# A change to a kernel

A Trainium2 kernel in raw Bass. Each change is traced through the code before it is run; then its result is given, and at the end why.

## The inputs

From the reference program:

~~~python
kernel_name = 'mk_sandwich_d1_jaxref_r8_8ca1ba'
_drawn_inputs = setup_inputs
def setup_inputs(seed: int=0):
    np.random.seed(seed)
    _w = jnp.asarray
    def _L0_attn_setup():
        import jax, jax.numpy as jnp
        import numpy as np
        key = jax.random.key(seed)
        k1, k2, k3, k4 = jax.random.split(key, 4)
        B, S, D_in, D_state, D_out = (8, 256, 128, 128, 128)
        x = jax.random.normal(k1, (B, S, D_in), dtype=jnp.float32)
        A = jax.random.uniform(k2, (D_state,), dtype=jnp.float32) * 0.1
        B_w = jax.random.uniform(k3, (D_state, D_in), dtype=jnp.float32, minval=-0.01, maxval=0.01)
        bound = 1.0 / np.sqrt(D_state)
        kw, kb = jax.random.split(k4)
        Wo = jax.random.uniform(kw, (D_out, D_state), dtype=jnp.float32, minval=-bound, maxval=bound)
        bo = jax.random.uniform(kb, (D_out,), dtype=jnp.float32, minval=-bound, maxval=bound)
        return {'x': x, 'A': A, 'B_w': B_w, 'Wo': Wo, 'bo': bo}
    _L0_attn_in = _L0_attn_setup()
    def _L0_ffn_setup():
        import jax, jax.numpy as jnp
        import numpy as np
        B, S, H = (2, 256, 128)
        E, I, K = (8, 512, 2)
        def _moe_forward(x, gate_w, wg, wu, wd):
            b, s, h = x.shape
            x_flat = x.reshape(-1, h)
            logits = x_flat @ gate_w.T
            top_v, top_i = jax.lax.top_k(logits, K)
            probs = jax.nn.softmax(top_v.astype(jnp.float32), axis=-1).astype(logits.dtype)
            one_hot = jax.nn.one_hot(top_i, E, dtype=probs.dtype)
            combine = jnp.einsum('tk,tke->et', probs, one_hot)
            def body(acc, ws):
                wge, wue, wde, we = ws
                hidden = jax.nn.silu(x_flat @ wge.T) * (x_flat @ wue.T)
                return (acc + we[:, None] * (hidden @ wde.T), None)
            out, _ = jax.lax.scan(body, jnp.zeros_like(x_flat), (wg, wu, wd, combine))
            return out.reshape(b, s, h)
        key = jax.random.key(seed)
        ks = jax.random.split(key, 5)
        scale_h = 1.0 / np.sqrt(H)
        scale_i = 1.0 / np.sqrt(I)
        x = jax.random.normal(ks[0], (B, S, H), dtype=jnp.float32)
        gate_w = jax.random.normal(ks[1], (E, H), dtype=jnp.float32) * scale_h
        wg = jax.random.normal(ks[2], (E, I, H), dtype=jnp.float32) * scale_h
        wu = jax.random.normal(ks[3], (E, I, H), dtype=jnp.float32) * scale_h
        wd = jax.random.normal(ks[4], (E, H, I), dtype=jnp.float32) * scale_i
        return {'x': x, 'gate_w': gate_w, 'wg': wg, 'wu': wu, 'wd': wd}
    _L0_ffn_in = _L0_ffn_setup()
    _d = {'L0_attn_x': _L0_attn_in['x'], 'L0_attn_A': _L0_attn_in['A'], 'L0_attn_B_w': _L0_attn_in['B_w'], 'L0_attn_Wo': _L0_attn_in['Wo'], 'L0_attn_bo': _L0_attn_in['bo'], 'L0_ffn_gate_w': _L0_ffn_in['gate_w'], 'L0_ffn_wg': _L0_ffn_in['wg'], 'L0_ffn_wu': _L0_ffn_in['wu'], 'L0_ffn_wd': _L0_ffn_in['wd']}
    _x0 = _d['L0_attn_x']
    _d['L0_attn_x'] = jax.random.normal(jax.random.fold_in(jax.random.key(seed), 1), (32, 256, 128), dtype=_x0.dtype)
    del _x0
    return _d
def setup_inputs(seed=0):
    import zlib
    import numpy as np
    out = dict(_drawn_inputs(seed))
    spreads = {}
    factors = {}
    for name, (base, spread) in spreads.items():
        noise = np.random.default_rng([zlib.crc32(name.encode()), seed]).standard_normal(out[name].shape)
        drawn = base * np.exp(spread * noise) if base else spread * noise
        out[name] = jnp.asarray(drawn.astype(out[name].dtype))
    for name, factor in factors.items():
        out[name] = (out[name] * factor).astype(out[name].dtype)
    return out
~~~

## The kernel

This version passes the check below. Parts that the changes do not touch are left out, as marked.

~~~python
from contextlib import ExitStack
import concourse.bass as bass
from concourse import mybir
F32 = mybir.dt.float32
F32R = mybir.dt.float32r
BF16 = mybir.dt.bfloat16
I32 = mybir.dt.int32
U32 = mybir.dt.uint32
ALU = mybir.AluOpType
ACT = mybir.ActivationFunctionType
AX = mybir.AxisListType
P = 128
EPS = 1e-5
def wait_for(eng, sem, value):
# ... lines 15 to 25 stand in the diff
        step(1, 1)
        lo = 2
    if lo < hi:
        with eng.Fori(lo // 2, hi // 2) as i:
            step(2 * i, 0)
            step(2 * i + 1, 1)
def build(nc, x, A, B_w, Wo, bo, gate_w, w_gate, w_up, w_down, out):
    NB, S, D = x.shape
    E, I, _ = w_gate.shape
    TPT = P // NB
    NT = S // TPT
    GT = 4
    NG = NT // GT
    NCH = 4
    GPC = NG // NCH
    IC = I // P
    NTOK = NT * P
# ... lines 43 to 48 stand in the diff
    x_sorted = nc.dram_tensor("x_sorted", [ROWS, D], F32, kind="Internal").ap()
    y_listed = nc.dram_tensor("y_listed", [MT * P, D], F32, kind="Internal").ap()
    ctx = ExitStack()
    with ctx:
        def sb(name, shape, dt=F32):
            return ctx.enter_context(nc.sbuf_tensor(name, shape, dt))
        def sem(name):
            return ctx.enter_context(nc.semaphore(name))
        ps = ctx.enter_context(nc.psum_tensor("ps", [P, 8, 512], F32))
        X = sb("X", [P, NT, D])
        H = sb("H", [P, NT, P])
# ... lines 60 to 64 left out
        ones_bf = sb("ones_bf", [P, P], BF16)
        ones_f = sb("ones_f", [P, P])
        below_f = sb("below_f", [E, E])
# ... lines 68 to 74 stand in the diff
        a_col = sb("a_col", [P, 1])
# ... lines 76 to 86 stand in the diff
        xeT_hi, xeT_lo = sb("xeT_hi", [P, 2, P], F32R), sb("xeT_lo", [P, 2, P], F32R)
        y_out = sb("y_out", [P, 2, D])
        xe = wstage[:, 0, :].rearrange("p (b d) -> p b d", b=XB)
        u_step = ps[:, 7, :]
        st = sb("st", [P, 2, GT, 6])
        mv = sb("mv", [P, 2, GT, 2])
        ve = sb("ve", [P, 2, GT])
        rs = sb("rs", [P, 2, GT])
# ... lines 95 to 108 left out
        pos = sb("pos", [P, 2, NT], I32)
        pos_w = sb("pos_w", [P, 2, 2, GT], I32)
        margin = sb("margin", [P, NT])
# ... lines 112 to 124 stand in the diff
        w_in = (w_in0, w_in1)
        pool_k, const_ok = sem("pool_k"), sem("const_ok")
        prep_t, prep_c = sem("prep_t"), sem("prep_c")
        w_t, w_hi_ok, w_lo_ok = sem("w_t"), sem("w_hi_ok"), sem("w_lo_ok")
        ln1_st, ln1_mv, ln1_ve, ln1_rs, ln1_x = (sem("ln1_" + n) for n in ("st", "mv", "ve", "rs", "x"))
        ln1_t, ln1_xT, bx_mm, bx_ok = sem("ln1_t"), sem("ln1_xT"), sem("bx_mm"), sem("bx_ok")
        u_ok, h_ok = sem("u_ok"), sem("h_ok")
        hs_ok, o_mm, o_st, o_mv, o_ve, o_rs, o_nm, o_n, x1_ok = (
            sem("o_" + n) for n in ("hs", "mm", "st", "mv", "ve", "rs", "nm", "n", "x1"))
        l2_st, l2_mv, l2_ve, l2_rs, l2_x, l2_t, l2_xT = (
            sem("l2_" + n) for n in ("st", "mv", "ve", "rs", "x", "t", "xT"))
# ... lines 136 to 158 stand in the diff
        def wg_parts(e):
            return [w[:, bass.ds(e * I, I)].rearrange("p (k i) -> p k i", k=IC) for w in (wg_hi, wg_lo)]
        def wu_parts(e):
            return [w[:, bass.ds(e * I, I)].rearrange("p (k i) -> p k i", k=IC) for w in (wu_hi, wu_lo)]
# ... lines 163 to 167 left out
        def _(sp):
            for c in range(NCH):
                for s in range(TPT):
                    sp.dma_start(X[s * NB:(s + 1) * NB, c * (NT // NCH):(c + 1) * (NT // NCH), :],
                                 x[:, c * (S // NCH) + s:(c + 1) * (S // NCH):TPT, :]).then_inc(x_in[c], 16)
                if c == 0:
                    sp.dma_start(small_w[:, 0, :], B_w).then_inc(small_in, 16)
                    sp.dma_start(small_w[:, 1, :], Wo).then_inc(small_in, 16)
# ... lines 176 to 181 stand in the diff
                    wait_for(sp, w_t, n - 1)
                    if which < 2:
                        src = w[bass.ds(e, 1), :, :].rearrange("a (k p) d -> p (a k) d", p=P)
                    else:
                        src = w[bass.ds(e, 1), :, :].rearrange("a d (k i) -> d (a k) i", i=P)
                    sp.dma_start(tiles4(wstage, u), src).then_inc(w_in[u], 16)
# ... lines 188 to 193 left out
            sp.wait_ge(w_t, NW)
            sp.wait_ge(tiles_ok, 1)
            sp.wait_ge(tailed, 16 * E)
            sp.wait_ge(fill_ok, 16 * E)
# ... lines 198 to 210 stand in the diff
                for b in range(XB):
                    load_rows(XB * i + b, b)
                    store_rows(XB * i + b - XB, b % 2)
            for b in range(XB):
                store_rows(MT - XB + b, b % 2)
            def store_out(g, u):
                sp.wait_ge(f_ok, g + 1)
                for s in range(TPT):
                    dst = out.rearrange("b (g t s) d -> g s b t d", t=GT, s=TPT)
                    sp.dma_start(dst[bass.ds(g, 1), s].rearrange("a b t d -> (a b) t d"),
                                 tiles4(tmp, u)[s * NB:(s + 1) * NB]).then_inc(out_ok[u], 16)
            in_pairs(sp, 0, NG, store_out)
            for u in range(2):
                sp.wait_ge(out_ok[u], 16 * TPT * NG // 2)
        @block.gpsimd
        def _(pool):
            pool.memset(ident[:], 0.0).then_inc(pool_k, 1)
            pool.memset(below[:], 0.0).then_inc(pool_k, 1)
            pool.memset(below_f[:], 0.0).then_inc(pool_k, 1)
            pool.memset(ones_bf[:], 1.0).then_inc(const_ok, 1)
# ... lines 231 to 236 stand in the diff
                               pattern=[[-1, P]], channel_multiplier=1).then_inc(const_ok, 1)
            pool.affine_select(out=below[:], in_=below[:], compare_op=ALU.is_ge, fill=1.0, base=0,
                               pattern=[[-1, P]], channel_multiplier=1).then_inc(const_ok, 1)
            pool.affine_select(out=below_f[:], in_=below_f[:], compare_op=ALU.is_ge, fill=1.0, base=0,
                               pattern=[[-1, E]], channel_multiplier=1).then_inc(const_ok, 1)
            iota = dict(allow_small_or_imprecise_dtypes=True)
            pool.iota(expert_id[:], [[0, GT], [1, E]], base=0, channel_multiplier=0, **iota).then_inc(const_ok, 1)
            pool.iota(expert_row[:], [[0, GT], [CAP, E]], base=0, channel_multiplier=0, **iota).then_inc(const_ok, 1)
            pool.iota(tile_no[:], [[1, MT]], base=0, channel_multiplier=0, **iota).then_inc(const_ok, 1)
# ... lines 246 to 252 stand in the diff
                def step(g, u):
                    pool.wait_ge(ready, g + 1)
                    pool.tensor_tensor(rs_[:, u, :], ve_[:, u, :], half[:], ALU.pow).then_inc(done, 1)
                return step
            in_pairs(pool, 0, NG, power(ve, rs, ln1_ve, ln1_rs))
            def route(g, u):
                pool.wait_ge(o_ve, g + 1)
                pool.tensor_tensor(rs[:, u, :], ve[:, u, :], half[:], ALU.pow).then_inc(o_rs, 1)
                pool.wait_ge(o_n, GT * g + GT)
                pool.tensor_tensor(X[:, bass.ds(GT * g, GT), :], X[:, bass.ds(GT * g, GT), :],
                                   tiles4(tmp, u), ALU.add).then_inc(x1_ok, 1)
# ... lines 264 to 266 left out
                pool.tensor_copy(pos[:, :, bass.ds(GT * g, GT)], pos_w[:, u, :, :]).then_inc(pos_kept, 1)
                for k in range(GT):
                    for c in range(2):
                        pool.indirect_dma_start(
                            out=x_sorted, out_offset=bass.IndirectOffsetOnAxis(
                                ap=pos_w[:, u, c, k:k + 1], axis=0),
                            in_=xh2[:, u, k * P:(k + 1) * P], in_offset=None,
                            bounds_check=ROWS - 1, oob_is_err=False).then_inc(scat[u], 16)
            in_pairs(pool, 0, NG, route)
            pool.wait_ge(tail_ok, 1)
            for e in range(E):
# ... lines 278 to 306 stand in the diff
            pe.transpose(ps[:, 0, 2 * P:2 * P + E], gate_in[:], ident[0:E, 0:E]).then_inc(prep_t, 1)
            pe.wait_ge(prep_c, 4)
            def bx_group(g, u):
# ... lines 310 to 316 left out
                pe.matmul(ps[:, 2 + u, :], BwT[:], tmp[:, u, :], start=True, stop=True).then_inc(bx_mm, 1)
# ... lines 318 to 329 left out
            def attend(g, u):
# ... lines 331 to 357 left out
                for k in range(GT - 1):
                    last = pe.matmul(rk[:, k + 1:GT, :], ones_bf[:],
                                     mem[:, u, k:k + 1, :].broadcast_to([P, GT - 1 - k, E]),
                                     start=False, stop=k == GT - 2)
                last.then_inc(rk_mm, 1)
            in_pairs(pe, 0, NG, attend)
            pe.wait_ge(ms_ok, NG)
# ... lines 365 to 376 stand in the diff
            def t_x(n, b, i):
                pe.wait_ge(xe_in[b], 16 * i + 16)
# ... lines 379 to 386 stand in the diff
                wait_for(pe, hid_ok, n - 1)
                for b, hi, lo in ((0, wg_hi, wg_lo), (2, wu_hi, wu_lo)):
                    acc = ps[:, b + u, :]
                    pe.matmul(acc, xeT_hi[:, u, :], hi[:, bass.ds(e * I, I)], start=True, stop=False)
                    pe.matmul(acc, xeT_hi[:, u, :], lo[:, bass.ds(e * I, I)], start=False, stop=False)
                    last = pe.matmul(acc, xeT_lo[:, u, :], hi[:, bass.ds(e * I, I)], start=False, stop=True)
                last.then_inc(gu_mm, 1)
# ... lines 394 to 400 left out
            def down(n, u, e):
                pe.wait_ge(hT_hi_ok, n + 1)
                pe.wait_ge(hT_lo_ok, n + 1)
                wait_for(pe, y_ok, n)
                for k in range(IC):
                    h, l = hT_hi[:, u, k * P:(k + 1) * P], hT_lo[:, u, k * P:(k + 1) * P]
                    pe.matmul(ps[:, 7, 0:2 * D], h, wd[:, bass.ds((e * IC + k) * 2 * D, 2 * D)],
                              start=k == 0, stop=False, skip_group_check=True)
# ... lines 409 to 438 stand in the diff
            act.activation(decay[:], a_col[:], ACT.Exp, scale=-1.0).then_inc(prep_c, 1)
            def bx_group(g, u):
                act.wait_ge(ln1_t, g + 1)
                wait_for(act, bx_mm, g - 1)
                act.copy(tmp[:, u, :], ps[:, u, :]).then_inc(ln1_xT, 1)
                act.wait_ge(bx_mm, g + 1)
                act.copy(H[:, bass.ds(GT * g, GT), :], tiles4(ps, 2 + u)).then_inc(bx_ok, 1)
            in_pairs(act, 0, NG, bx_group)
            for which, parts in enumerate((wg_parts, wu_parts, wd_parts)):
                def high(e, u, which=which, parts=parts):
                    act.wait_ge(w_t, which * E + e + 1)
                    act.copy(parts(e)[0], tiles4(ps, 4 + u)).then_inc(w_hi_ok, 1)
# ... lines 451 to 458 left out
            def attend(g, u):
# ... lines 460 to 464 left out
                for k in range(GT):
                    act.activation(tmp[:, u, k * P:(k + 1) * P], ps[:, 4 + u, k * P:(k + 1) * P], ACT.Identity,
                                   bias=nmr[:, u, k:k + 1], scale=rs[:, u, k:k + 1]).then_inc(o_n, 1)
# ... lines 468 to 494 left out
            with act.Fori(2, MT // 2) as i:
                for u in range(2):
                    n = 2 * i + u
                    xe_high(n, u)
                    hT_high(n - 2, u)
# ... lines 500 to 505 stand in the diff
            dve.tensor_scalar(a_col[:], a_col[:], 10.0, None, ALU.min).then_inc(prep_c, 1)
            dve.wait_ge(prep_t, 1)
            dve.tensor_copy(BwT[:], ps[:, 0, 0:P]).then_inc(prep_c, 1)
            dve.tensor_copy(WoT[:], ps[:, 0, P:2 * P]).then_inc(prep_c, 1)
            dve.tensor_copy(gateT[:], ps[:, 0, 2 * P:2 * P + E]).then_inc(prep_c, 1)
# ... lines 511 to 517 stand in the diff
                dve.tensor_scalar(ve_[:, u, :], mv_[:, u, :, 1], EPS, None, ALU.add).then_inc(s_ve, 1)
            def ln1(g, u):
                wait_for(dve, ln1_rs, g - 1)
                stats(lambda k: X[:, bass.ds(GT * g + k, 1), :], g, st, mv, ve, u, ln1_st, ln1_mv, ln1_ve)
                dve.wait_ge(ln1_rs, g + 1)
                wait_for(dve, ln1_t, g - 1)
                for k in range(GT):
                    dve.tensor_scalar(xT[:, u, k * P:(k + 1) * P], X[:, bass.ds(GT * g + k, 1), :],
                                      mv[:, u, k, 0:1], rs[:, u, k:k + 1],
                                      ALU.subtract, ALU.mult).then_inc(ln1_x, 1)
            for c in range(NCH):
                dve.wait_ge(x_in[c], 16 * TPT)
# ... lines 530 to 551 left out
            def attend(g, u):
# ... lines 553 to 555 left out
                dve.scalar_tensor_tensor(out=nmr[:, u, :], in0=mv[:, u, :, 0], scalar=-1.0, in1=rs[:, u, :],
                                         op0=ALU.mult, op1=ALU.mult).then_inc(o_nm, 1)
# ... lines 558 to 562 left out
                for k in range(GT):
                    dve.tensor_scalar(xh2[:, u, k * P:(k + 1) * P], X[:, bass.ds(GT * g + k, 1), :],
                                      mv2[:, u, k, 0:1], rs2[:, u, k:k + 1],
                                      ALU.subtract, ALU.mult).then_inc(l2_x, 1)
# ... lines 567 to 576 stand in the diff
                                  ALU.subtract).then_inc(mx_ok, 1)
                dve.wait_ge(mi_ok, GT * g + GT)
# ... lines 579 to 583 left out
                dve.tensor_tensor(mem[:, u, :, :], oh[:, u, 0, :, :], oh[:, u, 1, :, :], ALU.add).then_inc(mem_ok, 1)
                dve.wait_ge(mem_ok, g + 1)
                dve.tensor_reduce(gsum[:, u, :], mem[:, u, :, :].rearrange("p k e -> p e k"), AX.X,
                                  ALU.add).then_inc(gs_ok, 1)
# ... lines 588 to 590 left out
                dve.tensor_tensor(msum[:, u, :], gsum[:, u, :], msum[:, 1 - u, :], ALU.add).then_inc(ms_ok, 1)
                dve.wait_ge(rk_mm, g + 1)
                dve.tensor_tensor(rank[:, u, :, :], ps[:, 6 + u, 0:GT * E].rearrange("p (k e) -> p k e", k=GT),
                                  expert_row[:], ALU.add).then_inc(rk_ok, 1)
                dve.wait_ge(rk_ok, g + 1)
                for c in range(2):
                    dve.tensor_tensor(sel[:, u, c, :, :], oh[:, u, c, :, :], rank[:, u, :, :],
                                      ALU.mult).then_inc(sel_ok, 1)
                dve.wait_ge(sel_ok, 2 * g + 2)
# ... lines 600 to 666 stand in the diff
                dve.tensor_tensor(xeT_lo[:, u, :], ps[:, 6, 0:P], xeT_hi[:, u, :].bitcast(F32),
                                  ALU.subtract).then_inc(xe_lo, 1)
            def hidden(n, u):
                dve.wait_ge(silu_ok, n + 1)
                wait_for(dve, hT_t, n - 1)
                dve.tensor_tensor(hid[:, u, :], tmp[:, u, :], ps[:, 2 + u, :], ALU.mult).then_inc(hid_ok, 1)
            def hT_low(n, u):
                dve.wait_ge(hT_hi_ok, n + 1)
                wait_for(dve, y_mm, n - 1)
                dve.tensor_tensor(hT_lo[:, u, :], ps[:, 4 + u, :], hT_hi[:, u, :].bitcast(F32),
                                  ALU.subtract).then_inc(hT_lo_ok, 1)
# ... lines 678 to 700 left out
            hT_low(MT - 2, 0)
            y_copy(MT - 3, 1, MT // 2 - 2)
# ... lines 703 to 732 stand in the diff
            in_pairs(dve, 0, NG, finish)
_INS = ['L0_attn_x', 'L0_attn_A', 'L0_attn_B_w', 'L0_attn_Wo', 'L0_attn_bo', 'L0_ffn_gate_w',
# ... lines 735 to 752 left out
~~~

## The check

Each version is built for the chip and then run in the instruction-level simulator with its race detector on. The run must end, and the outputs must be finite and agree with the reference within bounds. A version can fail by a data race, a semaphore race, a deadlock, NaN or inf, wrong values, a read of memory that it has not written, or a refusal by the build. The simulator fills memory that was never written with NaN and refuses most reads of bytes that still belong to an earlier tile.

## Change 1, to the kernel above

~~~diff
--- before.py
+++ after.py
@@ -15,11 +15,14 @@
     if isinstance(value, int) and value <= 0:
         return
     eng.wait_ge(sem, value)
-def wait_apart(eng, settled, sem, value):
-    if not isinstance(value, int):
-        eng.lower_val(value)
+def wait_apart(eng, settled, *waits):
+    waits = [w for w in waits if not isinstance(w[1], int) or w[1] > 0]
+    for _, value in waits:
+        if not isinstance(value, int):
+            eng.lower_val(value)
     eng.wait_ge(settled, 1)
-    eng.wait_ge(sem, value)
+    for sem, value in waits:
+        eng.wait_ge(sem, value)
 def in_pairs(eng, lo, hi, step):
     if lo == 0:
         step(0, 0)
@@ -43,6 +46,7 @@
     CAP = NTOK + P
     MT = 2 * NTOK // P + E
     XB = 4
+    TPE = CAP // P
     SPARE = E * CAP
     ROWS = SPARE + E * P
     assert D == P and NB * TPT == P and NG % 2 == 0 and MT % XB == 0 and XB % 2 == 0 and I == GT * P
@@ -68,7 +72,8 @@
         half = sb("half", [P, GT])
         expert_id = sb("expert_id", [P, GT, E])
         expert_row = sb("expert_row", [P, GT, E])
-        tile_no = sb("tile_no", [E, MT])
+        tile_no = sb("tile_no", [P, MT])
+        eighths = sb("eighths", [1, MT // XB, XB])
         ecol = sb("ecol", [E, 2])
         tail_row = sb("tail_row", [P, E])
         decay = sb("decay", [P, 1])
@@ -76,11 +81,11 @@
         bo_row = sb("bo_row", [1, D])
         BwT, WoT = sb("BwT", [P, P]), sb("WoT", [P, P])
         gateT = sb("gateT", [P, E])
-        small_w = sb("small_w", [P, 2, P])
         gate_in = sb("gate_in", [E, P])
         wstage = sb("wstage", [P, 2, 512])
         xT = sb("xT", [P, 2, 512])
         tmp = sb("tmp", [P, 2, 512])
+        small_w = tmp[:, 1, 0:2 * P].rearrange("p (a i) -> p a i", a=2)
         xh2 = sb("xh2", [P, 2, 512])
         hid = sb("hid", [P, 2, 512])
         hT_hi, hT_lo = sb("hT_hi", [P, 2, 512], F32R), sb("hT_lo", [P, 2, 512], F32R)
@@ -112,13 +117,26 @@
         th = sb("th", [P, NT])
         prob = sb("prob", [P, 2, NT])
         tail = sb("tail", [P, E], I32)
-        cnt = sb("cnt", [E, 8])
-        cnt_i = sb("cnt_i", [E, 2], I32)
-        tb = sb("tb", [E, 4, MT])
-        tiles = sb("tiles", [1, 2, MT], I32)
+        tiles_of = sb("tiles_of", [P, E])
+        tiles_e = sb("tiles_e", [E, 1])
+        tiles_i = sb("tiles_i", [E, 1], I32)
+        level = sb("level", [E, TPE])
+        level_at = sb("level_at", [TPE, 1])
+        total = sb("total", [1, 3])
+        la, lb, lc, ld = (hid[0:n, h // 2, MT * (h % 2):MT * (h % 2) + MT] for h, n in enumerate((TPE, E, E, 1)))
+        rows = sb("rows", [1, MT], I32)
+        experts = sb("experts", [1, MT // XB], I32)
+        pk = sb("pk", [1, 2, MT // XB])
+        place_i = sb("place_i", [P, 2 * NT], I32)
+        place_t, place_e, place_n = (sb("place_" + n, [P, 2 * NT]) for n in ("t", "e", "n"))
+        pos_y = sb("pos_y", [P, 2, NT], I32)
+        last_i = sb("last_i", [P, NG], I32)
+        ratio = sb("ratio", [P, NT])
+        fst = sb("fst", [P, 2, GT, 6])
+        fmv = sb("fmv", [P, NT, 2])
+        fa, fb, fv = sb("fa", [P, NT]), sb("fb", [P, NT]), sb("fv", [P, NT])
+        halves = sb("halves", [P, NT])
         tail_i = sb("tail_i", [P, E], I32)
-        shift = sb("shift", [P, E])
-        pos_f, pos_y, pos_t = sb("pos_f", [P, 2 * NT]), sb("pos_y", [P, 2 * NT]), sb("pos_t", [P, 2 * NT])
         zero = sb("zero", [P, D])
         x_in = [sem(f"x_in{c}") for c in range(NCH)]
         small_in, w_in0, w_in1 = sem("small_in"), sem("w_in0"), sem("w_in1")
@@ -136,23 +154,26 @@
         lg_mm, lg_ok, mx_ok, mi_ok, oh_ok, mem_ok, gs_ok, ms_ok = (
             sem(n) for n in ("lg_mm", "lg_ok", "mx_ok", "mi_ok", "oh_ok", "mem_ok", "gs_ok", "ms_ok"))
         rk_mm, rk_ok, sel_ok, pos_ok = (sem(n) for n in ("rk_mm", "rk_ok", "sel_ok", "pos_ok"))
+        y_zero = sem("y_zero")
         pos_kept, pos_back = sem("pos_kept"), sem("pos_back")
         scat = [sem("scat0"), sem("scat1")]
-        yp, tl, ypos_ok = sem("yp"), sem("tl"), sem("ypos_ok")
+        tl, pl, wide = sem("tl"), sem("pl"), sem("wide")
         fill_ok = sem("fill_ok")
-        c_mm, c_ok, t_ok = sem("c_mm"), sem("c_ok"), sem("t_ok")
-        tiles_mm, tiles_ok, tail_ok, tailed = sem("tiles_mm"), sem("tiles_ok"), sem("tail_ok"), sem("tailed")
+        c_mm, l_ok = sem("c_mm"), sem("l_ok")
+        l_mm, tiles_ok, tail_ok, tailed = sem("l_mm"), sem("tiles_ok"), sem("tail_ok"), sem("tailed")
         xe_in = [sem(f"xe_in{b}") for b in range(XB)]
         xe_t, xe_hi, xe_lo = sem("xe_t"), sem("xe_hi"), sem("xe_lo")
         gu_mm, silu_ok, hid_ok, hT_t, hT_hi_ok, hT_lo_ok = (
             sem(n) for n in ("gu_mm", "silu_ok", "hid_ok", "hT_t", "hT_hi_ok", "hT_lo_ok"))
         y_mm, y_ok = sem("y_mm"), sem("y_ok")
         y_st = [sem("y_st0"), sem("y_st1")]
-        th_ok, pr_ok = sem("th_ok"), sem("pr_ok")
+        th_ok, pr_r, pr_ok = sem("th_ok"), sem("pr_r"), sem("pr_ok")
         gath = [sem("gath0"), sem("gath1")]
-        f_a, f_b, f_st, f_mv, f_ve, f_rs, f_n, f_ok = (
-            sem("f_" + n) for n in ("a", "b", "st", "mv", "ve", "rs", "n", "ok"))
+        f_kept = sem("f_kept")
+        mix_a, mixed = sem("mix_a"), sem("mixed")
+        f_st, f_mv, f_s, f_rs, f_n, f_ok = (sem("f_" + n) for n in ("st", "mv", "s", "rs", "n", "ok"))
         out_ok = [sem("out_ok0"), sem("out_ok1")]
+        CONSTANTS = 15 + XB
         NW = 3 * E
         def tiles4(buf, u):
             return buf[:, u, :].rearrange("p (k d) -> p k d", k=GT)
@@ -176,6 +197,11 @@
                     sp.dma_start(gate_in[:], gate_w).then_inc(small_in, 16)
                     sp.dma_start(bo_row[:], bo.rearrange("(a d) -> a d", a=1)).then_inc(small_in, 16)
                     sp.dma_start(a_col[:], A.rearrange("(d a) -> d a", a=1)).then_inc(small_in, 16)
+            sp.wait_ge(const_ok, CONSTANTS)
+            for k in range(MT // E):
+                sp.dma_start(y_listed[k * E * P:(k + 1) * E * P, :].rearrange("(a p) d -> p a d", p=P),
+                             zero[:].rearrange("p (a d) -> p a d", a=1).broadcast_to([P, E, D])
+                             ).then_inc(y_zero, 16)
             for which, w in enumerate((w_gate, w_up, w_down)):
                 def load(e, u, which=which, w=w):
                     n = which * E + e
@@ -198,13 +224,14 @@
             for u in range(2):
                 sp.wait_ge(scat[u], 16 * 2 * GT * NG // 2)
             def rows_of(n):
-                return sp.value_load(tiles[0:1, 0, bass.ds(n, 1)], min_val=0, max_val=ROWS - P)
+                return sp.value_load(rows[0:1, bass.ds(n, 1)], min_val=0, max_val=ROWS - P)
             def load_rows(n, b):
                 wait_for(sp, xe_t, n - XB + 1)
                 sp.dma_start(xe[:, b, :], x_sorted[bass.ds(rows_of(n), P), :]).then_inc(xe_in[b], 16)
             def store_rows(n, u):
                 sp.wait_ge(y_ok, n + 1)
                 sp.dma_start(y_listed[bass.ds(n * P, P), :], y_out[:, u, :]).then_inc(y_st[u], 16)
+            sp.wait_ge(y_zero, 16 * (MT // E))
             for b in range(XB):
                 load_rows(b, b)
             with sp.Fori(1, MT // XB) as i:
@@ -231,6 +258,7 @@
             pool.memset(ones_f[:], 1.0).then_inc(const_ok, 1)
             pool.memset(half[:], -0.5).then_inc(const_ok, 1)
             pool.memset(zero[:], 0.0).then_inc(const_ok, 1)
+            pool.memset(halves[:], -0.5).then_inc(const_ok, 1)
             pool.memset(msum[:], 0.0).then_inc(const_ok, 1)
             pool.wait_ge(pool_k, 3)
             pool.affine_select(out=ident[:], in_=ident[:], compare_op=ALU.not_equal, fill=1.0, base=0,
@@ -246,7 +274,9 @@
             pool.iota(ecol[:, 0:1], [[0, 1]], base=0, channel_multiplier=1, **iota).then_inc(const_ok, 1)
             pool.iota(ecol[:, 1:2], [[0, 1]], base=0, channel_multiplier=CAP, **iota).then_inc(const_ok, 1)
             pool.iota(tail_row[:], [[CAP, E]], base=0, channel_multiplier=1, **iota).then_inc(const_ok, 1)
-            pool.wait_ge(const_ok, 14)
+            for b in range(XB):
+                pool.memset(eighths[:, :, b], 8.0 ** b).then_inc(const_ok, 1)
+            pool.wait_ge(const_ok, CONSTANTS)
             for k in range(E):
                 pool.dma_start(x_sorted[SPARE + k * P:SPARE + (k + 1) * P, :], zero[:]).then_inc(fill_ok, 16)
             def power(ve_, rs_, ready, done):
@@ -278,29 +308,83 @@
                 pool.indirect_dma_start(
                     out=x_sorted, out_offset=bass.IndirectOffsetOnAxis(ap=tail[:, e:e + 1], axis=0),
                     in_=zero[:], in_offset=None, bounds_check=ROWS - 1, oob_is_err=False).then_inc(tailed, 16)
+            steps = [0]
+            def chained(ins):
+                steps[0] += 1
+                ins.then_inc(pl, 1)
+                pool.wait_ge(pl, steps[0])
+            va, vb = xT[:, 0, 0:2 * NT], xT[:, 0, 2 * NT:4 * NT]
+            flat = pos[:].rearrange("p c t -> p (c t)")
+            pool.wait_ge(pos_kept, NG)
             for u in range(2):
-                pool.wait_ge(y_st[u], 16 * MT // 2)
                 pool.wait_ge(scat[u], 16 * 2 * GT * NG // 2)
-            pool.wait_ge(ypos_ok, 1)
+            pool.wait_ge(wide, 1)
+            chained(pool.tensor_scalar(place_i[:], flat, 1.0 / P, (P - 1) / (2.0 * P), ALU.mult, ALU.subtract))
+            chained(pool.tensor_copy(place_t[:], place_i[:]))
+            chained(pool.memset(place_e[:], 0.0))
+            for e in range(1, E):
+                chained(pool.tensor_scalar(va, place_t[:], float(e * TPE), None, ALU.is_ge))
+                chained(pool.tensor_tensor(place_e[:], place_e[:], va, ALU.add))
+            chained(pool.tensor_scalar(va, place_e[:], float(TPE), None, ALU.mult))
+            chained(pool.tensor_tensor(vb, place_t[:], va, ALU.subtract))
+            chained(pool.memset(place_n[:], 0.0))
+            for e in range(E):
+                chained(pool.tensor_scalar(va, place_e[:], float(e), None, ALU.is_gt))
+                chained(pool.tensor_tensor(va, va, vb, ALU.add))
+                chained(pool.tensor_scalar(va, va, tiles_of[:, e:e + 1], None, ALU.min))
+                chained(pool.tensor_tensor(place_n[:], place_n[:], va, ALU.add))
+            chained(pool.partition_all_reduce(place_e[:], place_n[:], P, bass.bass_isa.ReduceOp.max))
+            width = 2 * NT
+            while width > NG:
+                if width == 2 * NT:
+                    one, two = place_e[:, 0:NT], place_e[:, NT:2 * NT]
+                else:
+                    one, two = (place_e[:, 0:width].rearrange("p (n h) -> p n h", h=2)[:, :, h] for h in range(2))
+                width //= 2
+                chained(pool.tensor_tensor(va[:, 0:width], two, one, ALU.subtract))
+                chained(pool.tensor_scalar(va[:, 0:width], va[:, 0:width], 0.0, None, ALU.max))
+                chained(pool.tensor_tensor(vb[:, 0:width], va[:, 0:width], one, ALU.add))
+                chained(pool.tensor_copy(place_e[:, 0:width], vb[:, 0:width]))
+            chained(pool.tensor_scalar(last_i[:], place_e[:, 0:NG], 0.5, 0.25, ALU.mult, ALU.subtract))
+            chained(pool.tensor_tensor(place_n[:], place_n[:], place_t[:], ALU.subtract))
+            chained(pool.tensor_scalar(place_n[:], place_n[:], float(P), None, ALU.mult))
+            chained(pool.tensor_copy(place_i[:], place_n[:]))
+            chained(pool.tensor_tensor(pos_y[:].rearrange("p c t -> p (c t)"), place_i[:], flat, ALU.add))
+            pool.wait_ge(pr_ok, 3)
             def gather(g, u):
-                wait_for(pool, f_b, GT * (g - 1))
-                if not isinstance(g, int):
-                    pool.wait_ge(gath[u], 8 * 2 * GT * (g - u))
-                pool.tensor_copy(pos_w[:, u, :, :], pos[:, :, bass.ds(GT * g, GT)]).then_inc(pos_back, 1)
-                wait_apart(pool, const_ok, pos_back, g + 1)
-                for k in range(GT):
-                    for c, buf in enumerate((xh2, hid)):
+                half_last = pool.value_load(last_i[0:1, bass.ds(g, 1)], min_val=0, max_val=MT // 2 - 1)
+                wait_apart(pool, const_ok, (y_st[0], half_last * 16 + 16), (y_st[1], half_last * 16 + 16),
+                           (gath[u], 0 if isinstance(g, int) else 8 * 2 * GT * (g - u)), (mixed, g - 1))
+                pool.tensor_copy(pos_w[:, u, :, :], pos_y[:, :, bass.ds(GT * g, GT)]).then_inc(pos_back, 1)
+                wait_apart(pool, const_ok, (pos_back, g + 1))
+                for k in range(GT):
+                    for c, buf in enumerate((xh2, xT)):
                         pool.indirect_dma_start(
                             out=buf[:, u, k * P:(k + 1) * P], out_offset=None, in_=y_listed,
-                            in_offset=bass.IndirectOffsetOnAxis(
-                                ap=pos_w[:, u, c, k:k + 1], axis=0),
+                            in_offset=bass.IndirectOffsetOnAxis(ap=pos_w[:, u, c, k:k + 1], axis=0),
                             bounds_check=MT * P - 1, oob_is_err=False).then_inc(gath[u], 16)
-                pool.wait_ge(f_ve, g + 1)
-                pool.tensor_tensor(rs[:, u, :], ve[:, u, :], half[:], ALU.pow).then_inc(f_rs, 1)
-            in_pairs(pool, 0, NG, gather)
+            def mix(g, u):
+                pool.wait_ge(gath[u], 8 * 2 * GT * (g - u) + 16 * 2 * GT)
+                pool.tensor_tensor(tiles4(xT, u), tiles4(xT, u),
+                                   ratio[:, bass.ds(GT * g, GT)].rearrange("p (k a) -> p k a", a=1)
+                                   .broadcast_to([P, GT, D]), ALU.mult).then_inc(mix_a, 1)
+                pool.wait_ge(mix_a, g + 1)
+                pool.tensor_tensor(H[:, bass.ds(GT * g, GT), :], tiles4(xT, u), tiles4(xh2, u),
+                                   ALU.add).then_inc(mixed, 1)
+            gather(0, 0)
+            gather(1, 1)
+            mix(0, 0)
+            with pool.Fori(1, NG // 2) as i:
+                gather(2 * i, 0)
+                mix(2 * i - 1, 1)
+                gather(2 * i + 1, 1)
+                mix(2 * i, 0)
+            mix(NG - 1, 1)
+            pool.wait_ge(f_s, 3)
+            pool.tensor_tensor(fv[:], fv[:], halves[:], ALU.pow).then_inc(f_rs, 1)
         @block.tensor
         def _(pe):
-            pe.wait_ge(const_ok, 14)
+            pe.wait_ge(const_ok, CONSTANTS)
             pe.wait_ge(small_in, 16 * 5)
             pe.transpose(ps[:, 0, 0:P], small_w[:, 0, :], ident[:])
             pe.transpose(ps[:, 0, P:2 * P], small_w[:, 1, :], ident[:])
@@ -365,12 +449,16 @@
             pe.wait_ge(rk_ok, NG)
             pe.matmul(ps[0:E, 0, 0:1], msum[:, 1, :], ones_bf[:, 0:1], start=True, stop=True)
             pe.matmul(ps[:, 0, E:2 * E], ones_bf[:], msum[:, 1, :], start=True, stop=True).then_inc(c_mm, 1)
-            pe.wait_ge(c_ok, 1)
-            pe.matmul(ps[0:E, 1, 0:1], below_f[:], cnt[:, 1:2], start=True, stop=True)
-            pe.matmul(ps[0:E, 1, 1:2], ones_f[0:E, 0:E], cnt[:, 1:2], start=True, stop=True).then_inc(c_mm, 1)
-            pe.wait_ge(t_ok, 1)
-            pe.matmul(ps[0:1, 2, 0:MT], ones_f[0:E, 0:1], tb[:, 2, :], start=True, stop=True)
-            pe.matmul(ps[0:1, 3, 0:MT], ones_f[0:E, 0:1], tb[:, 3, :], start=True, stop=True).then_inc(tiles_mm, 1)
+            pe.wait_ge(l_ok, 2)
+            pe.matmul(ps[0:TPE, 1, 0:1], level[:], ones_f[0:E, 0:1], start=True, stop=True)
+            pe.matmul(ps[0:1, 1, 2:3], ones_f[0:E, 0:1], tiles_e[:], start=True, stop=True).then_inc(l_mm, 1)
+            pe.wait_ge(l_ok, 3)
+            pe.matmul(ps[0:E, 2, 0:MT], ones_f[0:TPE, 0:E], la[:], start=True, stop=True).then_inc(l_mm, 1)
+            pe.wait_ge(l_ok, 5)
+            pe.matmul(ps[0:E, 3, 0:MT], ones_f[0:E, 0:E], lb[:], start=True, stop=False)
+            pe.matmul(ps[0:E, 3, 0:MT], below_f[:], lc[:], start=False, stop=True).then_inc(l_mm, 1)
+            pe.wait_ge(l_ok, 6)
+            pe.matmul(ps[0:1, 1, 4:4 + MT], ones_f[0:E, 0:1], la[0:E, :], start=True, stop=True).then_inc(l_mm, 1)
             pe.wait_ge(tiles_ok, 1)
             pe.wait_ge(w_lo_ok, NW)
             pe.wait_ge(w_hi_ok, NW)
@@ -379,8 +467,10 @@
                 wait_for(pe, xe_hi, n)
                 wait_for(pe, xe_lo, n)
                 pe.transpose(ps[:, 6, 0:P], xe[:, b, :], ident[:]).then_inc(xe_t, 1)
-            def expert_of(n):
-                return pe.value_load(tiles[0:1, 1, bass.ds(n, 1)], min_val=0, max_val=E - 1)
+            def experts_of(i):
+                packed = pe.value_load(experts[0:1, bass.ds(i, 1)], min_val=0, max_val=E ** (2 * XB - 1) - 1)
+                return [(packed // E ** j) % E for j in range(2 * XB - 1)]
+            assert E == 8
             def gate_up(n, u, e):
                 pe.wait_ge(xe_hi, n + 1)
                 pe.wait_ge(xe_lo, n + 1)
@@ -409,30 +499,32 @@
                     last = pe.matmul(ps[:, 7, 0:D], l, wd[:, bass.ds((e * IC + k) * 2 * D, D)],
                                      start=False, stop=k == IC - 1, skip_group_check=True)
                 last.then_inc(y_mm, 1)
+            first = experts_of(0)
             t_x(0, 0, 0)
-            gate_up(0, 0, expert_of(0))
+            gate_up(0, 0, first[3])
             t_x(1, 1, 0)
-            gate_up(1, 1, expert_of(1))
+            gate_up(1, 1, first[4])
             t_x(2, 2, 0)
             t_h(0, 0)
-            gate_up(2, 0, expert_of(2))
+            gate_up(2, 0, first[5])
             t_x(3, 3, 0)
             t_h(1, 1)
-            down(0, 0, expert_of(0))
-            gate_up(3, 1, expert_of(3))
+            down(0, 0, first[3])
+            gate_up(3, 1, first[6])
             with pe.Fori(1, MT // XB) as i:
+                listed = experts_of(i)
                 for b in range(XB):
                     n = XB * i + b
-                    now, before = expert_of(n), expert_of(n - 3)
                     t_x(n, b, i)
                     t_h(n - 2, b % 2)
-                    down(n - 3, 1 - b % 2, before)
-                    gate_up(n, b % 2, now)
+                    down(n - 3, 1 - b % 2, listed[b])
+                    gate_up(n, b % 2, listed[b + 3])
+            final = experts_of(MT // XB - 1)
             t_h(MT - 2, 0)
-            down(MT - 3, 1, expert_of(MT - 3))
+            down(MT - 3, 1, final[4])
             t_h(MT - 1, 1)
-            down(MT - 2, 0, expert_of(MT - 2))
-            down(MT - 1, 1, expert_of(MT - 1))
+            down(MT - 2, 0, final[5])
+            down(MT - 1, 1, final[6])
         @block.scalar
         def _(act):
             act.wait_ge(prep_c, 4)
@@ -500,6 +592,15 @@
                     silu(n, u)
             hT_high(MT - 2, 0)
             hT_high(MT - 1, 1)
+            act.wait_ge(f_s, 5)
+            def finish(g, u):
+                if not isinstance(g, int):
+                    act.wait_ge(out_ok[u], 8 * TPT * (g - u))
+                for k in range(GT):
+                    act.activation(tmp[:, u, k * P:(k + 1) * P], H[:, bass.ds(GT * g + k, 1), :], ACT.Identity,
+                                   bias=fb[:, bass.ds(GT * g + k, 1)],
+                                   scale=fa[:, bass.ds(GT * g + k, 1)]).then_inc(f_n, 1)
+            in_pairs(act, 0, NG, finish)
         @block.vector
         def _(dve):
             dve.wait_ge(small_in, 16 * 5)
@@ -511,7 +612,7 @@
             def stats(src, g, st_, mv_, ve_, u, s_st, s_mv, s_ve):
                 for k in range(GT):
                     dve.bn_stats(st_[:, u, k, :], src(k)).then_inc(s_st, 1)
-                wait_apart(dve, const_ok, s_st, GT * g + GT)
+                wait_apart(dve, const_ok, (s_st, GT * g + GT))
                 for k in range(GT):
                     dve.bn_aggr(mv_[:, u, k, :], st_[:, u, k, :]).then_inc(s_mv, 1)
                 dve.wait_ge(s_mv, GT * g + GT)
@@ -567,10 +668,10 @@
                 dve.wait_ge(lg_mm, g + 1)
                 dve.tensor_copy(lg[:, u, :, :], ps[:, 2 + u, 0:GT * E].rearrange("p (k e) -> p k e", k=GT)
                                 ).then_inc(lg_ok, 1)
-                wait_apart(dve, const_ok, lg_ok, g + 1)
+                wait_apart(dve, const_ok, (lg_ok, g + 1))
                 for k in range(GT):
                     dve.max(out=mx[:, u, k, :], in_=lg[:, u, k, :]).then_inc(mx_ok, 1)
-                wait_apart(dve, const_ok, mx_ok, (GT + 1) * g + GT)
+                wait_apart(dve, const_ok, (mx_ok, (GT + 1) * g + GT))
                 for k in range(GT):
                     dve.max_index(mi[:, u, k, :], mx[:, u, k, :], lg[:, u, k, :]).then_inc(mi_ok, 1)
                 dve.tensor_tensor(margin[:, bass.ds(GT * g, GT)], mx[:, u, :, 0], mx[:, u, :, 1],
@@ -600,67 +701,58 @@
                 wait_for(dve, pos_kept, g - 1)
                 with nc.allow_low_precision(reason="whole numbers below 2^24"):
                     dve.tensor_reduce(pos_w[:, u, :, :], sel[:, u, :, :, :], AX.X, ALU.add).then_inc(pos_ok, 1)
-            dve.wait_ge(const_ok, 14)
+            dve.wait_ge(const_ok, CONSTANTS)
             in_pairs(dve, 0, NG, attend)
+            steps = [0]
+            def chained(ins):
+                steps[0] += 1
+                ins.then_inc(tl, 1)
+                dve.wait_ge(tl, steps[0])
             dve.wait_ge(c_mm, 1)
-            cs = sem("cs")
-            dve.tensor_scalar(cnt_i[:, 0:1], ps[0:E, 0, 0:1], float(P - 1), None, ALU.add).then_inc(cs, 1)
             dve.tensor_tensor(tail[:], ps[:, 0, E:2 * E], tail_row[:], ALU.add).then_inc(tail_ok, 1)
-            dve.tensor_scalar(tail_i[:], ps[:, 0, E:2 * E], float(P - 1), None, ALU.add).then_inc(tl, 1)
-            dve.wait_ge(tl, 1)
-            dve.tensor_single_scalar(tail_i[:], tail_i[:], 7, ALU.arith_shift_right).then_inc(tl, 1)
-            dve.wait_ge(tl, 2)
-            dve.tensor_scalar(shift[:], tail_i[:], float(P), -float(CAP), ALU.mult, ALU.add).then_inc(tl, 1)
-            dve.wait_ge(cs, 1)
-            dve.tensor_single_scalar(cnt_i[:, 1:2], cnt_i[:, 0:1], 7, ALU.arith_shift_right).then_inc(cs, 1)
-            dve.wait_ge(cs, 2)
-            dve.tensor_copy(cnt[:, 1:2], cnt_i[:, 1:2]).then_inc(c_ok, 1)
-            dve.wait_ge(c_ok, 1)
-            dve.wait_ge(c_mm, 2)
-            dve.tensor_copy(cnt[:, 2:3], ps[0:E, 1, 0:1]).then_inc(cs, 1)
-            dve.tensor_tensor(cnt[:, 3:4], ps[0:E, 1, 0:1], cnt[:, 1:2], ALU.add).then_inc(cs, 1)
-            dve.tensor_copy(cnt[:, 6:7], ps[0:E, 1, 1:2]).then_inc(cs, 1)
-            dve.wait_ge(cs, 5)
-            dve.scalar_tensor_tensor(out=cnt[:, 4:5], in0=cnt[:, 2:3], scalar=-float(P), in1=ecol[:, 1:2],
-                                     op0=ALU.mult, op1=ALU.add).then_inc(cs, 1)
-            dve.tensor_scalar(cnt[:, 5:6], cnt[:, 6:7], -float(P), float(SPARE), ALU.mult, ALU.add
-                              ).then_inc(cs, 1)
-            dve.tensor_scalar(tb[:, 0, :], tile_no[:], cnt[:, 2:3], None, ALU.is_ge).then_inc(cs, 1)
-            dve.wait_ge(cs, 8)
-            dve.scalar_tensor_tensor(out=tb[:, 1, :], in0=tile_no[:], scalar=cnt[:, 3:4], in1=tb[:, 0, :],
-                                     op0=ALU.is_lt, op1=ALU.mult).then_inc(cs, 1)
-            dve.tensor_scalar(tb[:, 2, :], tile_no[:], float(P), cnt[:, 4:5], ALU.mult, ALU.add).then_inc(cs, 1)
-            dve.wait_ge(cs, 10)
-            dve.tensor_tensor(tb[:, 2, :], tb[:, 2, :], tb[:, 1, :], ALU.mult).then_inc(cs, 1)
-            dve.tensor_scalar(tb[:, 3, :], tb[:, 1, :], ecol[:, 0:1], None, ALU.mult).then_inc(cs, 1)
-            dve.tensor_scalar(tb[0:1, 0, :], tile_no[0:1, :], cnt[0:1, 6:7], None, ALU.is_ge).then_inc(cs, 1)
-            dve.wait_ge(cs, 13)
-            dve.tensor_scalar(tb[0:1, 1, :], tile_no[0:1, :], float(P), cnt[0:1, 5:6], ALU.mult,
-                              ALU.add).then_inc(cs, 1)
-            dve.wait_ge(cs, 14)
-            dve.tensor_tensor(tb[0:1, 1, :], tb[0:1, 1, :], tb[0:1, 0, :], ALU.mult).then_inc(cs, 1)
-            dve.wait_ge(cs, 15)
-            dve.tensor_tensor(tb[0:1, 2, :], tb[0:1, 2, :], tb[0:1, 1, :], ALU.add).then_inc(t_ok, 1)
-            dve.wait_ge(tiles_mm, 1)
-            dve.tensor_copy(tiles[:, 0, :], ps[0:1, 2, 0:MT]).then_inc(cs, 1)
-            dve.wait_ge(cs, 16)
-            dve.tensor_copy(tiles[:, 1, :], ps[0:1, 3, 0:MT]).then_inc(tiles_ok, 1)
+            chained(dve.tensor_scalar(tiles_i[:], ps[0:E, 0, 0:1], float(P - 1), None, ALU.add))
+            chained(dve.tensor_single_scalar(tiles_i[:], tiles_i[:], 7, ALU.arith_shift_right))
+            dve.tensor_copy(tiles_e[:], tiles_i[:]).then_inc(l_ok, 1)
+            dve.wait_ge(l_ok, 1)
+            dve.tensor_scalar(level[:], tile_no[0:E, 0:TPE], tiles_e[:, 0:1], None, ALU.min).then_inc(l_ok, 1)
+            chained(dve.tensor_scalar(tail_i[:], ps[:, 0, E:2 * E], float(P - 1), None, ALU.add))
+            chained(dve.tensor_single_scalar(tail_i[:], tail_i[:], 7, ALU.arith_shift_right))
+            dve.tensor_copy(tiles_of[:], tail_i[:]).then_inc(wide, 1)
+            dve.wait_ge(l_mm, 1)
+            chained(dve.tensor_copy(total[:, 0:1], ps[0:1, 1, 2:3]))
+            chained(dve.tensor_copy(level_at[:], ps[0:TPE, 1, 0:1]))
+            dve.tensor_scalar(la[:], tile_no[0:TPE, :], level_at[:, 0:1], None, ALU.is_ge).then_inc(l_ok, 1)
+            dve.wait_ge(l_mm, 2)
+            dve.tensor_scalar(lb[:], ps[0:E, 2, 0:MT], -1.0, tiles_e[:, 0:1], ALU.add, ALU.min).then_inc(l_ok, 1)
+            dve.tensor_scalar(lc[:], ps[0:E, 2, 0:MT], -1.0, tiles_e[:, 0:1], ALU.add, ALU.is_lt).then_inc(l_ok, 1)
+            chained(dve.tensor_scalar(ld[:], ps[0:1, 2, 0:MT], float(P), -float(P), ALU.mult, ALU.add))
+            dve.wait_ge(l_mm, 3)
+            dve.tensor_tensor(la[0:E, :], ps[0:E, 3, 0:MT], tile_no[0:E, :], ALU.is_le).then_inc(l_ok, 1)
+            chained(dve.tensor_scalar(total[:, 1:2], total[:, 0:1], -float(P), float(SPARE), ALU.mult, ALU.add))
+            chained(dve.tensor_scalar(lb[0:1, :], tile_no[0:1, :], float(P), total[:, 1:2], ALU.mult, ALU.add))
+            chained(dve.tensor_scalar(lc[0:1, :], tile_no[0:1, :], total[:, 0:1], None, ALU.is_lt))
+            chained(dve.tensor_tensor(ld[:], ld[:], lb[0:1, :], ALU.subtract))
+            dve.wait_ge(l_mm, 4)
+            chained(dve.tensor_scalar(la[0:1, :], ps[0:1, 1, 4:4 + MT], -1.0, None, ALU.add))
+            chained(dve.scalar_tensor_tensor(out=ld[:], in0=la[0:1, :], scalar=float(CAP), in1=ld[:],
+                                             op0=ALU.mult, op1=ALU.add))
+            chained(dve.tensor_tensor(ld[:], ld[:], lc[0:1, :], ALU.mult))
+            chained(dve.tensor_tensor(rows[:], ld[:], lb[0:1, :], ALU.add))
+            four = la[0:1, :].rearrange("p (i b) -> p i b", b=XB)
+            chained(dve.tensor_tensor(ld[:].rearrange("p (i b) -> p i b", b=XB), four, eighths[:], ALU.mult))
+            chained(dve.tensor_reduce(pk[:, 0, :], ld[:].rearrange("p (i b) -> p i b", b=XB), AX.X, ALU.add))
+            chained(dve.tensor_tensor(pk[:, 1, :], pk[:, 0, :], four[:, :, 0], ALU.subtract))
+            chained(dve.tensor_scalar(pk[:, 1, :], pk[:, 1, :], 1.0 / E, None, ALU.mult))
+            chained(dve.tensor_scalar(pk[:, 0, :], pk[:, 0, :], float(E ** 3), None, ALU.mult))
+            chained(dve.tensor_copy(experts[:, 0:1], pk[:, 0, 0:1]))
+            dve.tensor_tensor(experts[:, 1:], pk[:, 0, 1:], pk[:, 1, 0:MT // XB - 1], ALU.add).then_inc(tiles_ok, 1)
             dve.wait_ge(th_ok, 1)
             dve.tensor_scalar(prob[:, 0, :], th[:], 0.5, 0.5, ALU.mult, ALU.add).then_inc(pr_ok, 1)
             dve.tensor_scalar(prob[:, 1, :], th[:], -0.5, 0.5, ALU.mult, ALU.add).then_inc(pr_ok, 1)
-            dve.wait_ge(pos_kept, NG)
-            dve.tensor_copy(pos_f[:], pos[:].rearrange("p c t -> p (c t)")).then_inc(yp, 1)
-            dve.wait_ge(yp, 1)
-            dve.wait_ge(tl, 3)
-            dve.tensor_copy(pos_y[:], pos_f[:]).then_inc(yp, 1)
-            for e in range(1, E):
-                dve.wait_ge(yp, 2 * e)
-                dve.tensor_scalar(pos_t[:], pos_f[:], float(e * CAP), shift[:, e - 1:e], ALU.is_ge,
-                                  ALU.mult).then_inc(yp, 1)
-                dve.wait_ge(yp, 2 * e + 1)
-                dve.tensor_tensor(pos_y[:], pos_y[:], pos_t[:], ALU.add).then_inc(yp, 1)
-            dve.wait_ge(yp, 2 * E)
-            dve.tensor_copy(pos[:].rearrange("p c t -> p (c t)"), pos_y[:]).then_inc(ypos_ok, 1)
+            dve.wait_ge(pr_ok, 2)
+            dve.reciprocal(ratio[:], prob[:, 0, :]).then_inc(pr_r, 1)
+            dve.wait_ge(pr_r, 1)
+            dve.tensor_tensor(ratio[:], ratio[:], prob[:, 1, :], ALU.mult).then_inc(pr_ok, 1)
             def xe_low(n, u):
                 dve.wait_ge(xe_hi, n + 1)
                 wait_for(dve, gu_mm, n - 1)
@@ -703,30 +795,29 @@
             hT_low(MT - 1, 1)
             y_copy(MT - 2, 0, MT // 2 - 1)
             y_copy(MT - 1, 1, MT // 2 - 1)
-            dve.wait_ge(pr_ok, 2)
+            def final_stats(g, u):
+                dve.wait_ge(mixed, g + 1)
+                wait_for(dve, f_kept, g - 1)
+                for k in range(GT):
+                    dve.bn_stats(fst[:, u, k, :], H[:, bass.ds(GT * g + k, 1), :]).then_inc(f_st, 1)
+                wait_apart(dve, const_ok, (f_st, GT * g + GT))
+                for k in range(GT):
+                    dve.bn_aggr(mv[:, u, k, :], fst[:, u, k, :]).then_inc(f_mv, 1)
+                dve.wait_ge(f_mv, GT * g + GT)
+                dve.tensor_copy(fmv[:, bass.ds(GT * g, GT), :], mv[:, u, :, :]).then_inc(f_kept, 1)
+            in_pairs(dve, 0, NG, final_stats)
+            dve.wait_ge(f_kept, NG)
+            dve.tensor_tensor(fa[:], prob[:, 0, :], prob[:, 0, :], ALU.mult).then_inc(f_s, 1)
+            dve.wait_ge(f_s, 1)
+            dve.tensor_tensor(fv[:], fa[:], fmv[:, :, 1], ALU.mult).then_inc(f_s, 1)
+            dve.wait_ge(f_s, 2)
+            dve.tensor_scalar(fv[:], fv[:], EPS, None, ALU.add).then_inc(f_s, 1)
+            dve.wait_ge(f_rs, 1)
+            dve.tensor_tensor(fa[:], prob[:, 0, :], fv[:], ALU.mult).then_inc(f_s, 1)
+            dve.wait_ge(f_s, 4)
+            dve.scalar_tensor_tensor(out=fb[:], in0=fmv[:, :, 0], scalar=-1.0, in1=fa[:],
+                                     op0=ALU.mult, op1=ALU.mult).then_inc(f_s, 1)
             def finish(g, u):
-                if isinstance(g, int):
-                    dve.wait_ge(gath[u], 16 * 2 * GT)
-                else:
-                    dve.wait_ge(gath[u], 8 * 2 * GT * (g - u) + 16 * 2 * GT)
-                    dve.wait_ge(out_ok[u], 8 * TPT * (g - u))
-                for k in range(GT):
-                    c = slice(k * P, (k + 1) * P)
-                    dve.tensor_scalar(tmp[:, u, c], xh2[:, u, c], prob[:, 0, bass.ds(GT * g + k, 1)], None,
-                                      ALU.mult).then_inc(f_a, 1)
-                dve.wait_ge(f_a, GT * g + GT)
-                for k in range(GT):
-                    c = slice(k * P, (k + 1) * P)
-                    dve.scalar_tensor_tensor(out=tmp[:, u, c], in0=hid[:, u, c],
-                                             scalar=prob[:, 1, bass.ds(GT * g + k, 1)], in1=tmp[:, u, c],
-                                             op0=ALU.mult, op1=ALU.add).then_inc(f_b, 1)
-                dve.wait_ge(f_b, GT * g + GT)
-                stats(lambda k: tmp[:, u, k * P:(k + 1) * P], g, st, mv, ve, u, f_st, f_mv, f_ve)
-                dve.wait_ge(f_rs, g + 1)
-                for k in range(GT):
-                    c = slice(k * P, (k + 1) * P)
-                    dve.tensor_scalar(tmp[:, u, c], tmp[:, u, c], mv[:, u, k, 0:1], rs[:, u, k:k + 1],
-                                      ALU.subtract, ALU.mult).then_inc(f_n, 1)
                 dve.wait_ge(f_n, GT * g + GT)
                 dve.tensor_tensor(tiles4(tmp, u), tiles4(tmp, u), X[:, bass.ds(GT * g, GT), :],
                                   ALU.add).then_inc(f_ok, 1)
~~~

### Trace

1. The diff, hunk by hunk.
- `wait_apart` takes several (sem, value) pairs and drops ints ≤ 0.
- TPE = CAP // P; `tile_no` grows to P rows; `eighths` is new.
- `small_w` becomes a view of `tmp[:, 1, 0:256]`.
- `cnt`, `tb`, `tiles`, `shift`, `pos_f` and `pos_t` go. `la..ld` (views of `hid`), `rows`, `experts`, `pk`, the `place_*` tensors, `last_i`, `ratio`, `fst`, `fmv`, `fa/fb/fv` and `halves` come. Semaphores are renamed, and CONSTANTS = 19.
- SP zeroes `y_listed` and reads `rows`.
- Pool computes places, gathers during the MoE loop, and mixes into H.
- PE has new small matmuls (banks 1, 2, 3) and packed experts.
- ACT applies the final affine. DVE has the new tile list, ratio and final statistics.

2. Sizes: NB=32, S=256, so TPT=4, NT=64, NG=16, NTOK=8192, CAP=8320, TPE=65, MT=136, MT//XB=34, MT//E=17. The divisions are exact, so the 17 zeroing DMAs of 1024 rows cover all 17408 rows of `y_listed`.

3. Does `const_ok` reach 19? The old count was 14. `halves` adds one and four `eighths` memsets add XB=4. All of them precede Pool's own wait, and none depends on SP, so the early SP wait ends.

4. Is the `small_w` alias overwritten early? PE transposes it, `prep_t` follows, DVE copies, and ACT passes `act.wait_ge(prep_c, 4)` before `act.copy(tmp[:, u, :], ...)`. The a_col increment and three copies make that four, so the first `tmp` write shown follows PE's reads.

5. The tile list. `level[e,t]` = min(t, tiles_e). Summed over e, it gives the first index of each level. `la[t,j]` = j ≥ level_at[t], whose column sum minus 1 is the level of tile j. Bank 3 sums min(level, tiles) plus `below_f` (1 where k<m) times `lc`, which is the start index of (e, level). Counting starts ≤ j, minus 1, gives the expert. For j ≥ total the level is 64, tiles_e is at most 64, every start equals total, and the expert is 7: still legal. `rows` there is SPARE + (j − total)·128. Total is at least 128, so j − total ≤ 7 and the row is at most ROWS − P.

6. Handshake. `l_ok`: tiles_e 1, level 2, la 3, lb and lc 5, la[0:E] 6. PE waits 2, 3, 5, 6. `l_mm` runs 1 to 4, and DVE waits each before reading banks 1, 2, 3, 1. While DVE reads bank 2 for `ld`, PE may write bank 3, a different bank; the Trainium skill's PSUM page makes collisions a matter of bank and quadrant. Before `la[0:E]` is rewritten, l_mm ≥ 3 shows that PE has finished with the old `la`, `lb` and `lc`. Same-engine reads go through `chained`, which waits on completion; DVE's drain alone would not make them safe.

7. Do the `hid` views overlap? la is slot 0 columns 0:136, lb slot 0 136:272, lc slot 1 0:136, ld slot 1 136:272. They are disjoint. `hidden` writes `hid` later on DVE, after the chain. `experts` is made from `pk` only.

8. Packing. experts[i] = 512·pk0[i] + pk0[i−1] without its first digit. Digits 0..2 are tiles 4i−3..4i−1 and digits 3..6 are tiles 4i..4i+3. In the loop `listed[b]` is n−3 and `listed[b + 3]` is n. The tail, group 33, has 133→4, 134→5, 135→6. The largest value is 8^7−1 = 2097151, under 2^24, so fp32 holds it exactly.

9. Places on Pool. pos/128 − 127/256 lies within 0.4961 of the floor, so rounding to nearest yields the floor. The Trainium skill does not state Pool's rounding; this formula and the later ·0.5 − 0.25 both rest on nearest. `place_n` sums min(tiles_of[e], t + (e < own)), the same order as step 5. The maximum goes across partitions, then 128→64→32→16, four tokens and two choices per group. For v=2h, h−0.25→h; for 2h+1, h+0.25→h. The range is 0..67, within `value_load`. `pos_y` = 128·(place_n − place_t) + pos. Each step waits on `pl`, so the page's warning that consecutive Pool instructions are no barrier between cores is met.

10. Does a gather see landed rows? It waits for `half_last * 16 + 16` on both `y_st`, covering tiles 0..2h+1. Can one semaphore count mix two stores in flight? `y_copy` is left out, but its calls pass MT // 2 − 2 for tile 133, consistent with a wait for the previous store of that slot; its wait line is not shown. Stores are then one at a time per semaphore.

11. Gathers now overlap later stores to other rows of `y_listed`. Could the detector call that a race? `in_=y_listed` names the whole tensor, while the rows touched are those in `pos_w`. The existing scatters name all of `x_sorted` while fills to its SPARE part and other scatters are unordered, so indirect accesses appear to be judged by the rows touched. Unwritten rows are closed by the zeroing, with `sp.wait_ge(y_zero, 16 * (MT // E))` ahead of any store. This stays the main doubt.

12. Slot reuse in the gather. gather(2,0) needs gath[0] ≥ 128 and mixed ≥ 1; mix(0,0) has been issued, so both arrive. gather(15,1) needs 64·14 = 896 and mixed ≥ 14; mixes 0..13 precede it. mix(15) waits 896+128 = 1024. `pos_w` is rewritten only after that slot's gathers end. `xT`, `xh2` and H were last used in attend; c_mm, rk_ok and the wait on `wide` follow that, and scat is waited for `xh2`'s DMA reads. The printed MoE lines use wstage, tmp, hid and hT instead. The scratch `va/vb` in `xT` slot 0 is finished by `pl`.

13. Deadlock? Pool needs stores, which need SP, DVE, PE and ACT; none of those waits on Pool's mix until DVE's `final_stats`, after its last `y_copy`. `ratio` needs th_ok, already waited at that place before. The waits removed with DVE's old finish (gath, out_ok) reappear in mix and in ACT's finish: g=2 needs 32·2 = 64 = 16·TPT.

14. Final mathematics. H = y0 + (p1/p0)·y1; variance p0²·var + EPS; fa = p0·rs; fb = −mean·fa. That matches the old normalisation. `f_s` runs 1, 2, 3, Pool raises it to the power, then 4, 5; ACT waits 5. final_stats(g) waits f_kept ≥ g−1 before reusing its slot. ACT overwrites `tmp` after `f_s` 5, which follows every `hidden`.

15. Space: about 5896 bytes per partition go and 6420 come, growth near half a KiB before alignment. The total cannot be formed from the printed lines.

16. Weighing. Counts, arithmetic and reuse close. The riskiest new access is the gather from `y_listed` beside running stores, closed by the two `y_st` waits from `last_i` and by the zeroing. Residual risks are the detector's treatment of that tensor (B), Pool's rounding (F) and space (H). The forecast is a pass.

Verdict before the run: it passes the check (chance of passing: 69 in 100).

### Result

The version passed the check.

## Why change 1 passed

A near version failed with a data race:

~~~text
RaceCondition: Single-core race (core 0)
READ(xT) without proper synchronization with prior op WRITE(xT) that updates gath1 to 928, but this READ only waited on gath1 >= 896. The prior op is SDMA packets on SWDGE queue 0 (qPoolDynamic) engines 0,1,2,3,4,5,6,7,8,9,10,11,12,13,14,15 (#265 on engine 0).
Prior Instruction I-1055 :  PL DMACopy out=[dt.float32@xT_set+512:[[1024, 128], [1, 128]]] in=[dt.float32@y_listed_set:[[128, 17408], [1, 128]], dt.int32@pos_w_set+12:[[16, 128], [1, 1]], R[Pool_val_17407_1053]] queue=qPoolDynamic mode=Copy oob_is_err=False cce_op=AluOpType.bypass single_packet=False ant_dge_precooked=False  update:S[gath1]+=16
[cut]
~~~

From that version to this one:

~~~diff
--- before.py
+++ after.py
@@ -365,5 +365,5 @@
                             bounds_check=MT * P - 1, oob_is_err=False).then_inc(gath[u], 16)
             def mix(g, u):
-                pool.wait_ge(gath[u], 16 * 2 * GT if isinstance(g, int) else 8 * 2 * GT * (g - u) + 16 * 2 * GT)
+                pool.wait_ge(gath[u], 8 * 2 * GT * (g - u) + 16 * 2 * GT)
                 pool.tensor_tensor(tiles4(xT, u), tiles4(xT, u),
                                    ratio[:, bass.ds(GT * g, GT)].rearrange("p (k a) -> p k a", a=1)
~~~

The most fragile place is the last mix. `mix(NG - 1, 1)` is called with a Python integer, 15, while `gath[1]` has been counting since group 1.

Slot 1 receives 16·2·4 = 128 per group, so groups 1 to 13 bring it to 896 and group 15's eight gathers to 1024. The passing line `pool.wait_ge(gath[u], 8 * 2 * GT * (g - u) + 16 * 2 * GT)` gives 64·14 + 128 = 1024. It also gives 128 for `mix(0, 0)`.

The near version used `16 * 2 * GT if isinstance(g, int)`, hence 128 at group 15, which was met long before. The strongest earlier waits were those of the loop's `mix` for group 13, 64·12 + 128, and of `gather` for slot reuse at group 15, 64·14, both 896: the message's `gath1 >= 896`. The unlanded write raises `gath1` to 928, the second gather of group 15 (`k` 0, into `xT`, slot 1). The reader is the `tensor_tensor` in `mix` that multiplies `tiles4(xT, u)`; the message cuts off its id, but names a READ of `xT`.

The rule is in the message and in the DMA page: only the full completion count shows that the data has landed. Issuing the gathers earlier on the same Pool queue is not enough.

The trace in hindsight. The forecast was right. Step 12 decided it: "mix(15) waits 896+128 = 1024" is exactly the count that the near version lacked.

Step 6 overstates: "Same-engine reads go through `chained`". The read of `tiles_e` for `level` is instead held by `dve.wait_ge(l_ok, 1)`; its conclusion stands. The other numbers recount, including 5896 and 6420 bytes in step 15.

Step 10 rested on the left-out body of `y_copy`, step 11 on a guess about how indirect accesses are judged, step 9 on unstated rounding, step 15 on an incomplete total. The pass settles, for this build and simulator, the detector's view of `y_listed`, the rounding and the space. Rounding on a chip is not run.

To carry over. When a loop over two slots is peeled, evaluate each semaphore wait for the peeled last trip as well as the first: a shortcut for integer indices that fits trip 0 leaves the last trip waiting on a count already passed.
